# A change to a kernel

A Trainium2 kernel in raw Bass. Each change is traced through the code before it is run; then its result is given, and at the end why.

## The inputs

From the reference program:

~~~python
kernel_name = 'mk_adj_resnorm_d1_adj_r2_423bc6'
~~~

The reference program's inputs, by name, type and shape:

~~~text
x: float32 [16, 512, 384]
adj: float32 [16, 512, 512]
L0_gnn_wq: float32 [384, 384]
L0_gnn_bq: float32 [384]
L0_gnn_wk: float32 [384, 384]
L0_gnn_bk: float32 [384]
L0_gnn_wv: float32 [384, 384]
L0_gnn_bv: float32 [384]
L0_gnn_wo: float32 [384, 384]
L0_gnn_bo: float32 [384]
L0_gnn_w1: float32 [384, 1536]
L0_gnn_b1: float32 [1536]
L0_gnn_w2: float32 [1536, 384]
L0_gnn_b2: float32 [384]
L0_gnn_alpha1: float32 [384]
L0_gnn_gamma1: float32 [384]
L0_gnn_alpha2: float32 [384]
L0_gnn_gamma2: float32 [384]
~~~

## The kernel

This version passes the check below. Parts that the changes do not touch are left out, as marked.

~~~python
from contextlib import ExitStack
import concourse.bass as bass
from concourse import mybir
FP32 = mybir.dt.float32
FP32R = mybir.dt.float32r
ALU = mybir.AluOpType
ACT = mybir.ActivationFunctionType
P = 128
B, N, D = 16, 512, 384
H = 8
DH = D // H
F = 1536
TT = N // P
KT = D // P
JT = F // P
LAST = B - 1
EPS_RMS = 1e-6
EPS_LN = 1e-5
BIG = 3.0e38
DMA = 16
def pieces_of_head(h):
    out, f, end = [], h * DH, (h + 1) * DH
    while f < end:
        t = f // P
        n = min(end, (t + 1) * P) - f
        out.append((t, f - t * P, f - h * DH, n))
        f += n
    return out
def heads_of_tile(t):
    return [h for h in range(H) if any(p[0] == t for p in pieces_of_head(h))]
LO = 64
V_COLS = LO + DH
STACK_DMAS = [2 * len(heads_of_tile(t)) for t in range(KT)]
PAIRS = 2 * H
AHEAD = 3
SIDE = {0: ["k2"], 1: ["v0", "v1"], 2: ["v2", "v3"], 6: ["q0"], 8: ["k0"], 10: ["q1"], 12: ["k1"], 14: ["q2"]}
XT_AT = (2, 3, 4)
PROLOGUE_USES = ["q0", "k0", "q1", "k1", "q2"]
PARTS_HI = {"q": (0, 2), "k": (0,)}
PROJECTIONS = [f"{kind}{t}" for t in range(KT) for kind in "qk"]
SHARED_USES = [s for p in range(PAIRS) for s in ([f"pv{(p // 2 - 1) % H}"] if p % 2 else []) + SIDE.get(p, [])]
assert len(SHARED_USES) % 2 == 0
def left_out(step, b):
    if not isinstance(b, int):
        return False
    return b == 0 and step == "pv7" or b == LAST and step in PROLOGUE_USES
def batch_of(step, b):
    if step == "pv7":
        return b - 1
    return b + 1 if step in PROLOGUE_USES else b
def shared_bank(step, prologue=False):
    return (PROLOGUE_USES if prologue else SHARED_USES).index(step) % 2
def use_before(step, b):
    at = SHARED_USES.index(step)
    for s in SHARED_USES[at % 2:at:2][::-1]:
        if not left_out(s, b):
            return s, batch_of(s, b)
    if isinstance(b, int) and b == 0:
        return PROLOGUE_USES[at % 2::2][-1], 0
    s = [s for s in SHARED_USES[at % 2::2] if not left_out(s, b - 1)][-1]
    return s, batch_of(s, b - 1)
def steps_of(p, b, kinds):
    return [(s, s[:-1], int(s[-1])) for s in SIDE.get(p, []) if s[:-1] in kinds and not left_out(s, b)]
def pair_at(b, p):
    return b + p // PAIRS, p % PAIRS // 2, p % 2
def pairs_of(b, p):
    if isinstance(b, int) and not 0 <= b + p // PAIRS < B:
        return []
    return [pair_at(b, p)]
def wait_past(eng, sem, value):
    if isinstance(value, int) and value <= 0:
        return
    eng.wait_ge(sem, value)
def wait_apart(eng, sem, value, passed):
    if isinstance(value, int):
        wait_past(eng, sem, value)
    else:
        eng.compute_val(value)
        eng.wait_ge(passed, 1)
        eng.wait_ge(sem, value)
class Shared:
    def __init__(self, nc, stack):
        def sb(name, shape, dt=FP32):
            return stack.enter_context(nc.sbuf_tensor(name, shape, dt))
        self.wo_hi = sb("wo_hi", [P, KT, D], FP32R)
        self.wo_lo = sb("wo_lo", [P, KT, D], FP32R)
        self.ctx_a = sb("ctx_a", [P, KT, N])
        self.ctx_b = sb("ctx_b", [P, KT, N])
        self.ctx_loaded = stack.enter_context(nc.semaphore("ctx_loaded"))
        self.ctx_summed = stack.enter_context(nc.semaphore("ctx_summed"))
    def load_context(self, sp, ctx_dram, b):
        for part, buf in enumerate((self.ctx_a, self.ctx_b)):
            sp.dma_start(buf[:, :, :], ctx_dram[b, part].rearrange("(k p) n -> p k n", p=P))\
              .then_inc(self.ctx_loaded, DMA)
    def sum_context(self, pool, b):
        pool.wait_ge(self.ctx_loaded, 2 * DMA * (b + 1))
        for k in range(KT):
            pool.tensor_tensor(self.ctx_a[:, k, :], self.ctx_a[:, k, :], self.ctx_b[:, k, :], ALU.add)\
                .then_inc(self.ctx_summed, 1)
def attention_phase(nc, shared, xT, adj, wq, bqT, wk, bkT, wv, bv, wo, ctx_dram):
    ctx = ExitStack()
    with ctx:
        def sb(name, shape, dt=FP32):
            return ctx.enter_context(nc.sbuf_tensor(name, shape, dt))
        def pb(name, shape):
            return ctx.enter_context(nc.psum_tensor(name, shape, FP32))
        def sem(name):
            return ctx.enter_context(nc.semaphore(name))
# ... lines 109 to 118 left out
        adj_first = sb("adj_first", [P, 2, N])
        probs = sb("probs", [P, 8, N])
        pT_hi = sb("pT_hi", [P, 2, TT, TT, P], FP32R)
        pT_lo = sb("pT_lo", [P, 2, TT, TT, P], FP32R)
# ... lines 123 to 129 left out
        row_sum = sb("row_sum", [P, 2 * TT])
        inv_sum = sb("inv_sum", [P, 2 * TT])
        ps_s = [pb(f"ps_s{i}", [P, N]) for i in range(2)]
        ps_t = [pb(f"ps_t{i}", [P, 2, N]) for i in range(2)]
# ... lines 134 to 153 left out
        logits_ready = sem("logits_ready")
        neg_max_ready = sem("neg_max_ready")
        exp_done = sem("exp_done")
        inv_done = sem("inv_done")
        probs_ready = [sem(f"probs_ready{i}") for i in range(2)]
        transposed = sem("transposed")
        pT_hi_done = sem("pT_hi_done")
        pT_lo_done = sem("pT_lo_done")
        pv_ready = sem("pv_ready")
        ctx_staged = sem("ctx_staged")
        ctx_stored = [sem(f"ctx_stored{i}") for i in range(2)]
        bq_scaled = sem("bq_scaled")
        wo_loaded = sem("wo_loaded")
        wo_hi_done = sem("wo_hi_done")
        wo_split = sem("wo_split")
        wo_raw = shared.ctx_a[:, :, 0:D]
        def score_no(b, h, qt):
            return H * TT * b + TT * h + qt + 1
        def ring(h, qt):
            return (TT * h + qt) % 8
        def pair_no(b, h, pair):
            return 2 * H * b + 2 * h + pair + 1
        def proj_at(kind, t):
            return PROJECTIONS.index(f"{kind}{t}")
        def proj_no(b, kind, t):
            return 2 * KT * b + proj_at(kind, t) + 1
        def proj_hi_no(b, kind, t, parts):
            return 3 * KT * b + sum(len(PARTS_HI[s[0]]) for s in PROJECTIONS[:proj_at(kind, t)]) + parts
        def context_at(b, p):
            return pairs_of(b, p - 2) if p % 2 else []
        block = ctx.enter_context(nc.Block())
        @block.sync
        def _(sp):
            def load_xT(b):
                sp.dma_start(xT_raw[:, :, :], xT[b].rearrange("(k p) n -> p k n", p=P)).then_inc(xT_loaded, DMA)
            def load_adj(tile, b, pair, loaded):
                rows = adj[b, 2 * pair * P:2 * (pair + 1) * P, :]
                sp.dma_start(tile, rows.rearrange("(t p) k -> p t k", p=P)).then_inc(loaded, DMA)
            def load_adj_pair(b, pair):
                wait_apart(sp, logits_ready, score_no(b - 1, H - 1, 2 * pair + 1), zeroed)
                load_adj(adj_s[:, 2 * pair:2 * pair + 2, :], b, pair, adj_loaded[pair])
            def stack_projection(b, kind, t, earlier):
                if not isinstance(earlier, int) or earlier >= 0:
                    wait_apart(sp, scores_ready, score_no(earlier, heads_of_tile(t)[-1], TT - 1), zeroed)
                wait_apart(sp, proj_lo, proj_no(b, kind, t), zeroed)
                sp.wait_ge(proj_hi, proj_hi_no(b, kind, t, len(PARTS_HI[kind])))
                for h in heads_of_tile(t):
                    for tile, src, dst, n in pieces_of_head(h):
                        if tile != t:
                            continue
                        for part, row in enumerate((dst, DH + dst)):
                            if kind == "q":
                                to = q_both[row:row + n, h, :, :]
                                part_of = stage[kind][src:src + n, part:part + 2, :]
                            else:
                                to, part_of = k_hl[row:row + n, h, :], stage[kind][src:src + n, part, :]
                            sp.dma_start(to.bitcast(FP32), part_of.bitcast(FP32)).then_inc(stacked[kind][t], DMA)
            def store_context(b, h):
                sp.wait_ge(ctx_staged, H * b + h + 1)
                for part, row in enumerate((0, LO)):
                    sp.dma_start(ctx_dram[b, part, h * DH:(h + 1) * DH, :],
                                 ctx_stage[row:row + DH, h % 2, :]).then_inc(ctx_stored[h % 2], DMA)
            def batch(b, last=False):
                for p in range(PAIRS):
                    if p == 0 and not last:
                        sp.wait_ge(xT_split, KT * (b + 1))
                        load_xT(b + 1)
                    if p == 1 and not last:
                        wait_apart(sp, logits_ready, score_no(b, 0, 1), zeroed)
                        load_adj(adj_first[:, :, :], b + 1, 0, adj_first_loaded)
                    if p == 1 and last:
                        sp.wait_ge(wo_split, 1)
                        for par in range(2):
                            sp.wait_ge(ctx_stored[par], 2 * DMA * H // 2)
                        shared.load_context(sp, ctx_dram, 0)
                    if p in (11, 12) and not last:
                        load_adj_pair(b + 1, p - 11)
                    for step, kind, t in steps_of(p - 1, b, "qk"):
                        of = batch_of(step, b)
                        stack_projection(of, kind, t, of - 1)
                    for of, h, _ in context_at(b, p):
                        store_context(of, h)
            wide = probs[:, :, :].rearrange("p a n -> p (a n)")
            for i, (n, w) in enumerate((("q", wq), ("k", wk), ("v", wv))):
                sp.dma_start(wide[:, i * KT * D:(i + 1) * KT * D].rearrange("p (k n) -> p k n", k=KT),
                             w.rearrange("(k p) n -> p k n", p=P)).then_inc(w_loaded[n], DMA)
                if n == "q":
                    load_xT(0)
                    sp.dma_start(bq_c[:, :], bqT).then_inc(consts_loaded, DMA)
                    sp.dma_start(bk_c[:, :], bkT).then_inc(consts_loaded, DMA)
            sp.wait_ge(zeroed, 1)
            sp.dma_start(bv_c[0:DH, :], bv).then_inc(consts_loaded, DMA)
            load_adj(adj_first[:, :, :], 0, 0, adj_first_loaded)
            load_adj(adj_s[:, 2:4, :], 0, 1, adj_loaded[1])
            load_adj(adj_s[:, 0:2, :], 0, 0, adj_loaded[0])
            sp.dma_start(wo_raw, wo.rearrange("(k p) d -> p k d", p=P)).then_inc(wo_loaded, DMA)
            for step in PROLOGUE_USES:
                stack_projection(0, step[0], int(step[1]), -1)
            batch(0)
            with sp.Fori(1, LAST) as b:
                batch(b)
            batch(LAST, last=True)
            store_context(LAST, H - 1)
            for par in range(2):
                sp.wait_ge(ctx_stored[par], 2 * DMA * B * H // 2)
        @block.gpsimd
        def _(pool):
            def xT_low(b, k):
                wait_apart(pool, xT_hi_done, KT * b + k + 1, consts_ready)
                pool.tensor_tensor(xT_lo[:, k, :], xT_raw[:, k, :], xT_hi[:, k, :].bitcast(FP32),
                                   ALU.subtract).then_inc(xT_split, 1)
            def normalise(b, h, pair):
                at = ring(h, 2 * pair + 1)
                wait_apart(pool, inv_done, pair_no(b, h, pair), consts_ready)
                pool.tensor_scalar(probs[:, at, :], probs[:, at, :], inv_sum[:, at:at + 1], None,
                                   ALU.mult).then_inc(probs_ready[1], 1)
            def batch(b, last=False):
                for p in range(PAIRS):
                    for pair in pairs_of(b, p + AHEAD - 1):
                        normalise(*pair)
                    if p in XT_AT and not last:
                        xT_low(b + 1, p - XT_AT[0])
                    if p == 6 and last:
                        shared.sum_context(pool, 0)
            pool.memset(bv_c[:, :], 0.0).then_inc(zeroed, 1)
            pool.memset(v_s[:, :, :, DH:LO].bitcast(FP32), 0.0).then_inc(consts_ready, 1)
            pool.memset(ident[:, :], 0.0).then_inc(consts_ready, 1)
            pool.wait_ge(consts_ready, 2)
            pool.affine_select(out=ident[:, :], in_=ident[:, :], compare_op=ALU.not_equal, fill=1.0,
                               base=0, pattern=[[-1, P]], channel_multiplier=1).then_inc(consts_ready, 1)
            for k in range(KT):
                xT_low(0, k)
            pool.wait_ge(wo_loaded, DMA)
            pool.tensor_copy(shared.wo_hi[:, :, :], wo_raw).then_inc(wo_hi_done, 1)
            pool.wait_ge(wo_hi_done, 1)
            pool.tensor_tensor(shared.wo_lo[:, :, :], wo_raw, shared.wo_hi[:, :, :].bitcast(FP32), ALU.subtract)\
                .then_inc(wo_split, 1)
            for p in range(AHEAD - 1):
                normalise(0, p // 2, p % 2)
            batch(0)
            with pool.Fori(1, LAST) as b:
                batch(b)
            batch(LAST, last=True)
        @block.scalar
        def _(act):
            def project_hi(b, kind, t, bank):
                act.wait_ge(proj_ready, proj_no(b, kind, t))
                if t > 0:
                    act.wait_ge(stacked[kind][t - 1], DMA * STACK_DMAS[t - 1] * (b + 1))
                else:
                    wait_past(act, stacked[kind][KT - 1], DMA * STACK_DMAS[KT - 1] * b)
                bias = bq_c if kind == "q" else bk_c
                nc.scalar.activation(stage[kind][:, 0, :], ps_g[bank][:, :], ACT.Identity,
                                     bias=bias[:, t:t + 1]).then_inc(proj_hi, 1)
                if kind == "q":
                    act.wait_ge(proj_hi, proj_hi_no(b, kind, t, 1))
                    nc.scalar.activation(stage[kind][:, 2, :], stage[kind][:, 0, :].bitcast(FP32), ACT.Copy)\
                      .then_inc(proj_hi, 1)
            def xT_high(b, k):
                act.wait_ge(xT_loaded, DMA * (b + 1))
                wait_past(act, v_ready, TT * b)
                nc.scalar.activation(xT_hi[:, k, :], xT_raw[:, k, :], ACT.Copy).then_inc(xT_hi_done, 1)
            def v_hi(b, kt):
                act.wait_ge(v_ready, TT * b + kt + 1)
                wait_past(act, pv_ready, H * b)
                nc.scalar.activation(v_s[:, kt, :, 0:DH],
                                     ps_g[shared_bank(f"v{kt}")][:, 0:D].rearrange("p (h d) -> p h d", h=H),
                                     ACT.Copy)\
                  .then_inc(v_hi_done, 1)
            def exponent(b, h, qt):
                at = ring(h, qt)
                act.wait_ge(neg_max_ready, pair_no(b, h, qt // 2))
                nc.scalar.activation(probs[:, at, :], probs[:, at, :], ACT.Exp,
                                     bias=neg_max[:, at:at + 1], accum_out=row_sum[:, at:at + 1])\
                  .then_inc(exp_done, 1)
            def pT_high(b, h, pair):
                act.wait_ge(transposed, pair_no(b, h, pair))
                wait_past(act, pv_ready, H * b + h - 1)
                nc.scalar.activation(pT_hi[:, h % 2, 2 * pair:2 * pair + 2, :, :],
                                     ps_t[pair][:, :, :].rearrange("p q (k i) -> p q k i", k=TT), ACT.Copy)\
                  .then_inc(pT_hi_done, 1)
            def stage_context(b, h):
                act.wait_ge(pv_ready, H * b + h + 1)
                wait_past(act, ctx_stored[h % 2], 2 * DMA * (H // 2 * b + h // 2))
                bank = shared_bank(f"pv{h}")
                nc.scalar.activation(ctx_stage[0:V_COLS, h % 2, :], ps_g[bank][0:V_COLS, :], ACT.Identity,
                                     bias=bv_c[0:V_COLS, h:h + 1]).then_inc(ctx_staged, 1)
            def batch(b, last=False):
                for p in range(PAIRS):
                    for of, h, pair in pairs_of(b, p - 1):
                        pT_high(of, h, pair)
                    for of, h, pair in pairs_of(b, p + AHEAD):
                        exponent(of, h, 2 * pair)
                        exponent(of, h, 2 * pair + 1)
                    for of, h, _ in context_at(b, p):
                        stage_context(of, h)
                    for step, kind, t in steps_of(p, b, ("v", "q", "k")):
                        if kind == "v":
                            v_hi(b, t)
                        else:
                            project_hi(batch_of(step, b), kind, t, shared_bank(step))
                    if p in XT_AT and not last:
                        xT_high(b + 1, p - XT_AT[0])
            for k in range(KT):
                xT_high(0, k)
            act.wait_ge(consts_loaded, 3 * DMA)
            act.wait_ge(consts_ready, 3)
            act.wait_ge(bq_scaled, 1)
            def prologue_hi(step):
                project_hi(0, step[0], int(step[1]), shared_bank(step, prologue=True))
            for step in PROLOGUE_USES[:-1]:
                prologue_hi(step)
            for p in range(AHEAD):
                for qt in range(2 * (p % 2), 2 * (p % 2) + 2):
                    exponent(0, p // 2, qt)
            prologue_hi(PROLOGUE_USES[-1])
            batch(0)
            with act.Fori(1, LAST) as b:
                batch(b)
            batch(LAST, last=True)
            pT_high(LAST, H - 1, 1)
            stage_context(LAST, H - 1)
        @block.vector
        def _(dve):
            def project_lo(b, kind, t, bank):
                dve.wait_ge(proj_hi, proj_hi_no(b, kind, t, 1))
                bias = bq_c if kind == "q" else bk_c
                nc.vector.scalar_tensor_tensor(out=stage[kind][:, 1, :], in0=ps_g[bank][:, :],
                                               scalar=bias[:, t:t + 1], in1=stage[kind][:, 0, :].bitcast(FP32),
                                               op0=ALU.add, op1=ALU.subtract).then_inc(proj_lo, 1)
            def v_lo(b, kt):
                dve.wait_ge(v_hi_done, TT * b + kt + 1)
                nc.vector.tensor_tensor(v_s[:, kt, :, LO:V_COLS],
                                        ps_g[shared_bank(f"v{kt}")][:, 0:D].rearrange("p (h d) -> p h d", h=H),
                                        v_s[:, kt, :, 0:DH].bitcast(FP32), ALU.subtract).then_inc(v_lo_done, 1)
            def logits(b, h, pair):
                for qt in (2 * pair, 2 * pair + 1):
                    at = ring(h, qt)
                    rows = adj_first[:, qt, :] if h == 0 and pair == 0 else adj_s[:, qt, :]
                    wait_apart(dve, scores_ready, score_no(b, h, qt), consts_loaded)
                    if h == 0 and pair == 0:
                        wait_apart(dve, adj_first_loaded, DMA * (b + 1), consts_loaded)
                    elif h == 0 or h == 1 and pair == 0:
                        wait_apart(dve, adj_loaded[pair], DMA * (b + 1), consts_loaded)
                    wait_apart(dve, transposed, pair_no(b, h, pair) - 4, consts_loaded)
                    nc.vector.tensor_tensor_reduce(out=probs[:, at, :], in0=ps_s[qt % 2][:, :],
                                                   in1=rows, scale=1.0, scalar=-BIG,
                                                   op0=ALU.add, op1=ALU.max,
                                                   accum_out=row_max[:, at:at + 1]).then_inc(logits_ready, 1)
            def negate_max(b, h, pair):
                at = ring(h, 2 * pair)
                dve.wait_ge(logits_ready, score_no(b, h, 2 * pair + 1))
                nc.vector.tensor_scalar(neg_max[:, at:at + 2], row_max[:, at:at + 2], -1.0, None, ALU.mult)\
                    .then_inc(neg_max_ready, 1)
            def invert_sum(b, h, pair):
                at = ring(h, 2 * pair)
                dve.wait_ge(exp_done, score_no(b, h, 2 * pair + 1))
                nc.vector.reciprocal(inv_sum[:, at:at + 2], row_sum[:, at:at + 2]).then_inc(inv_done, 1)
            def normalise(b, h, pair):
                at = ring(h, 2 * pair)
                dve.wait_ge(inv_done, pair_no(b, h, pair))
                nc.vector.tensor_scalar(probs[:, at, :], probs[:, at, :], inv_sum[:, at:at + 1], None,
                                        ALU.mult).then_inc(probs_ready[0], 1)
            def pT_low(b, h, pair):
                dve.wait_ge(pT_hi_done, pair_no(b, h, pair))
                s = slice(2 * pair, 2 * pair + 2)
                nc.vector.tensor_tensor(pT_lo[:, h % 2, s, :, :].rearrange("p q k i -> p (q k i)"),
                                        ps_t[pair][:, :, :].rearrange("p q n -> p (q n)"),
                                        pT_hi[:, h % 2, s, :, :].rearrange("p q k i -> p (q k i)").bitcast(FP32),
                                        ALU.subtract).then_inc(pT_lo_done, 1)
            def batch(b, last=False):
                for p in range(PAIRS):
                    for ahead in pairs_of(b, p + AHEAD):
                        logits(*ahead)
                    for pair in pairs_of(b, p + AHEAD - 1):
                        invert_sum(*pair)
                    for ahead in pairs_of(b, p + AHEAD):
                        negate_max(*ahead)
                    for step, kind, t in steps_of(p - 1, b, "qk"):
                        project_lo(batch_of(step, b), kind, t, shared_bank(step))
                    for pair in pairs_of(b, p - 1):
                        pT_low(*pair)
                    for pair in pairs_of(b, p + AHEAD - 1):
                        normalise(*pair)
                    for _, _, kt in steps_of(p, b, "v"):
                        v_lo(b, kt)
            wide = probs[:, :, :].rearrange("p a n -> p (a n)")
            steps = 0
            for i, n in enumerate("qkv"):
                w_raw = wide[:, i * KT * D:(i + 1) * KT * D]
                dve.wait_ge(w_loaded[n], DMA)
                if n == "q":
                    nc.vector.tensor_scalar(w_raw, w_raw, DH ** -0.5, None, ALU.mult).then_inc(w_step, 1)
                    steps += 1
                    dve.wait_ge(w_step, steps)
                hi, lo = (w[n][:, :, :].rearrange("p k n -> p (k n)") for w in (w_hi, w_lo))
                nc.vector.tensor_copy(hi, w_raw).then_inc(w_step, 1)
                steps += 1
                dve.wait_ge(w_step, steps)
                nc.vector.tensor_tensor(lo, w_raw, hi.bitcast(FP32), ALU.subtract).then_inc(w_ready[n], 1)
                if n == "k":
                    dve.wait_ge(consts_loaded, 3 * DMA)
                    nc.vector.tensor_scalar(bq_c[:, :], bq_c[:, :], DH ** -0.5, None, ALU.mult)\
                        .then_inc(bq_scaled, 1)
            dve.wait_ge(bq_scaled, 1)
            dve.wait_ge(w_ready["v"], 1)
            def prologue_lo(step):
                project_lo(0, step[0], int(step[1]), shared_bank(step, prologue=True))
            for step in PROLOGUE_USES[:-1]:
                prologue_lo(step)
            for p in range(AHEAD):
                logits(0, p // 2, p % 2)
                negate_max(0, p // 2, p % 2)
            prologue_lo(PROLOGUE_USES[-1])
            for p in range(AHEAD - 1):
                invert_sum(0, p // 2, p % 2)
                normalise(0, p // 2, p % 2)
            batch(0)
            with dve.Fori(1, LAST) as b:
                batch(b)
            batch(LAST, last=True)
            pT_low(LAST, H - 1, 1)
        @block.tensor
        def _(pe):
            def wait_for_bank(step, b):
                user, of = use_before(step, b)
                kind, no = user[:-1], int(user[-1])
                if kind == "v":
                    pe.wait_ge(v_lo_done, TT * of + no + 1)
                elif kind == "pv":
                    pe.wait_ge(ctx_staged, H * of + no + 1)
                else:
                    pe.wait_ge(proj_lo, proj_no(of, kind, no))
            def three_passes(out, pairs, done):
                n = 0
                for (a_hi, a_lo), (b_hi, b_lo) in pairs:
                    for lhsT, rhs in ((a_hi, b_hi), (a_hi, b_lo), (a_lo, b_hi)):
                        last = nc.tensor.matmul(out, lhsT=lhsT, rhs=rhs, start=(n == 0),
                                                stop=(n == 3 * len(pairs) - 1))
                        n += 1
                last.then_inc(done, 1)
            def project(b, kind, t, bank):
                cols = slice(t * P, (t + 1) * P)
                three_passes(ps_g[bank][:, :],
                             [((w_hi[kind][:, k, cols], w_lo[kind][:, k, cols]),
                               (xT_hi[:, k, :], xT_lo[:, k, :])) for k in range(KT)], proj_ready)
            def project_v(b, kt):
                toks = slice(kt * P, (kt + 1) * P)
                three_passes(ps_g[shared_bank(f"v{kt}")][:, 0:D],
                             [((xT_hi[:, k, toks], xT_lo[:, k, toks]),
                               (w_hi["v"][:, k, :], w_lo["v"][:, k, :])) for k in range(KT)], v_ready)
            def scores(b, h, qt):
                if qt == 0:
                    for t, *_ in pieces_of_head(h):
                        pe.wait_ge(stacked["q"][t], DMA * STACK_DMAS[t] * (b + 1))
                        pe.wait_ge(stacked["k"][t], DMA * STACK_DMAS[t] * (b + 1))
                wait_past(pe, logits_ready, score_no(b, h, qt) - 2)
                toks = slice(qt * P, (qt + 1) * P)
                nc.tensor.matmul(ps_s[qt % 2][:, :], lhsT=q_both[:, h, 0, toks], rhs=k_hl[:, h, :],
                                 start=True, stop=False)
                nc.tensor.matmul(ps_s[qt % 2][:, :], lhsT=q_both[:, h, 1, toks], rhs=k_hl[:, h, :],
                                 start=False, stop=True).then_inc(scores_ready, 1)
            def transpose_probs(b, h, pair):
                for i in range(2):
                    pe.wait_ge(probs_ready[i], pair_no(b, h, pair))
                wait_past(pe, pT_lo_done, pair_no(b, h, pair) - 2)
                for j in range(2):
                    for kt in range(TT):
                        last = nc.tensor.transpose(ps_t[pair][:, j, kt * P:(kt + 1) * P],
                                                   probs[:, ring(h, 2 * pair + j), kt * P:(kt + 1) * P],
                                                   ident[:, :])
                last.then_inc(transposed, 1)
            def attend(b, h):
                if h == 0:
                    pe.wait_ge(v_lo_done, TT * b + TT)
                pe.wait_ge(pT_lo_done, pair_no(b, h, 1))
                out = ps_g[shared_bank(f"pv{h}")][0:V_COLS, :]
                for kt in range(TT):
                    v_head = v_s[:, kt, h, :]
                    for part, pT in enumerate((pT_hi[:, h % 2], pT_lo[:, h % 2])):
                        last = nc.tensor.matmul(out, lhsT=v_head, rhs=pT[:, :, kt, :],
                                                start=(kt == 0 and part == 0), stop=(kt == TT - 1 and part == 1))
                last.then_inc(pv_ready, 1)
            def batch(b, last=False):
                for p in range(PAIRS):
                    for of, h, pair in pairs_of(b, p + AHEAD):
                        scores(of, h, 2 * pair)
                        scores(of, h, 2 * pair + 1)
                    transpose_probs(b, p // 2, p % 2)
                    for of, h, _ in context_at(b, p):
                        wait_for_bank(f"pv{h}", b)
                        attend(of, h)
                    for step, kind, t in steps_of(p, b, ("v", "q", "k")):
                        wait_for_bank(step, b)
                        if kind == "v":
                            project_v(b, t)
                        else:
                            of = batch_of(step, b)
                            if t == 0 and kind == "q":
                                pe.wait_ge(xT_split, KT * (of + 1))
                            project(of, kind, t, shared_bank(step))
            pe.wait_ge(consts_ready, 3)
            pe.wait_ge(xT_split, KT)
            def prologue_project(i):
                step = PROLOGUE_USES[i]
                pe.wait_ge(w_ready[step[0]], 1)
                if i >= 2:
                    pe.wait_ge(proj_lo, i - 1)
                project(0, step[0], int(step[1]), shared_bank(step, prologue=True))
            for i in range(len(PROLOGUE_USES) - 1):
                prologue_project(i)
            for p in range(AHEAD):
                for qt in range(2 * (p % 2), 2 * (p % 2) + 2):
                    scores(0, p // 2, qt)
            prologue_project(len(PROLOGUE_USES) - 1)
            pe.wait_ge(w_ready["v"], 1)
            batch(0)
            with pe.Fori(1, LAST) as b:
                batch(b)
            batch(LAST, last=True)
            wait_for_bank("pv7", B)
            attend(LAST, H - 1)
def feed_forward_phase(nc, shared, x, ctx_dram, bo, w1, b1T, w2, b2, alpha1, gamma1, alpha2, gamma2, out):
    ctx = ExitStack()
    with ctx:
        def sb(name, shape, dt=FP32):
            return ctx.enter_context(nc.sbuf_tensor(name, shape, dt))
        def pb(name, shape):
            return ctx.enter_context(nc.psum_tensor(name, shape, FP32))
        def sem(name):
            return ctx.enter_context(nc.semaphore(name))
        BUFS = 3
        wo_hi, wo_lo, ctx_a = shared.wo_hi, shared.wo_lo, shared.ctx_a
        w1_hi = sb("w1_hi", [P, KT, F], FP32R)
        w1_lo = sb("w1_lo", [P, KT, F], FP32R)
        w2_hi = sb("w2_hi", [P, JT, D], FP32R)
        w2_lo = sb("w2_lo", [P, JT, D], FP32R)
        ctx_hi = sb("ctx_hi", [P, KT, N], FP32R)
        ctx_lo = sb("ctx_lo", [P, KT, N], FP32R)
        x1 = sb("x1", [P, TT, D])
        x1T_hi = sb("x1T_hi", [P, KT, N], FP32R)
        x1T_lo = sb("x1T_lo", [P, KT, N], FP32R)
        hidden = sb("hidden", [P, BUFS, N])
        h_hi = sb("h_hi", [P, JT, N], FP32R)
        h_lo = sb("h_lo", [P, JT, N], FP32R)
        y = sb("y", [P, TT, D])
        z = sb("z", [P, TT, D])
        squares = [sb(f"squares{i}", [P, D], mybir.dt.bfloat16) for i in range(2)]
        b1_c = sb("b1_c", [P, JT])
        bo_b = sb("bo_b", [P, D])
        b2_b = sb("b2_b", [P, D])
        alpha1_b = sb("alpha1_b", [P, D])
        gamma1_b = sb("gamma1_b", [P, D])
        alpha2_b = sb("alpha2_b", [P, D])
        gamma2_b = sb("gamma2_b", [P, D])
        ident = sb("ident2", [P, P])
        minus_half = sb("minus_half", [P, TT])
        sum_sq = [sb(f"sum_sq{i}", [P, TT]) for i in range(2)]
        mean_sq = [sb(f"mean_sq{i}", [P, TT]) for i in range(2)]
        rms = [sb(f"rms{i}", [P, TT]) for i in range(2)]
        stats = sb("stats", [P, TT, 6])
        mean_var = sb("mean_var", [P, TT, 2])
        var_eps = sb("var_eps", [P, TT])
        inv_std = sb("inv_std", [P, TT])
        ps_h = [pb(f"ps_h{i}", [P, N]) for i in range(BUFS)]
        ps_x = [pb(f"ps_x{i}", [P, N]) for i in range(KT)]
        ps_y = [pb(f"ps_y{i}", [P, N]) for i in range(2)]
        chunk_loaded = [sem(f"chunk_loaded{i}") for i in range(6)]
        chunk_hi = sem("chunk_hi")
        chunk_lo = sem("chunk_lo")
        consts_loaded = sem("consts2_loaded")
        consts_ready = sem("consts2_ready")
        ctx_summed = shared.ctx_summed
        ctx_hi_done = sem("ctx_hi_done")
        ctx_split = sem("ctx_split")
        x1_rows_loaded = sem("x1_rows_loaded")
        xbo_ready = sem("xbo_ready")
        wo_ready = sem("wo_ready")
        resid1_ready = sem("resid1_ready")
        squared1 = sem("squared1")
        mean1_ready = sem("mean1_ready")
        rms1_ready = sem("rms1_ready")
        scaled1 = sem("scaled1")
        x1_ready = sem("x1_ready")
        x1_transposed = sem("x1_transposed")
        x1T_hi_done = sem("x1T_hi_done")
        x1T_lo_done = sem("x1T_lo_done")
        up_ready = sem("up_ready")
        hidden_ready = sem("hidden_ready")
        first_consts_loaded = sem("first_consts_loaded")
        h_hi_done = sem("h_hi_done")
        h_lo_done = sem("h_lo_done")
# ... lines 646 to 661 left out
        def flat(a):
            return a.rearrange("p a b -> p (a b)")
        JC = JT // 3
        CHUNKS = []
# ... lines 666 to 671 left out
        CHUNK_BEFORE = {3: 0, 4: 1, 5: 4}
        CHUNK_AT = {2: 3, 5: 4, 8: 5}
        CTX_AT = {3: 0, 4: 1, 5: 2}
        WO_AT = {8: 0, 9: 1, 10: 2, 11: 3}
        block = ctx.enter_context(nc.Block())
        @block.sync
        def _(sp):
            def rows(ap):
                return ap.rearrange("(t p) d -> p t d", p=P)
            def load_chunk(i):
                if i in CHUNK_BEFORE:
                    sp.wait_ge(chunk_lo, CHUNK_BEFORE[i] + 1)
                buf, src, _, _ = CHUNKS[i]
                if len(src.shape) == 3:
                    buf = buf.rearrange("p (a b) -> p a b", b=src.shape[2])
                sp.dma_start(buf, src).then_inc(chunk_loaded[i], DMA)
            def load_z_rows(b):
                sp.dma_start(z[:, :, :], rows(x[b])).then_inc(z_rows_loaded, DMA)
            def load_x1_rows(b):
                sp.dma_start(x1[:, :, :], rows(x[b])).then_inc(x1_rows_loaded, DMA)
            def store(b, t):
                sp.wait_ge(out_ready, TT * b + t + 1)
                sp.dma_start(out[b, t * P:(t + 1) * P, :], z[:, t, :]).then_inc(out_stored, DMA)
            def batch(b, first=False, last=False):
                if not last:
                    sp.wait_ge(ctx_split, KT * (b + 1))
                    shared.load_context(sp, ctx_dram, b + 1)
                if not first:
                    for t in (TT - 2, TT - 1):
                        store(b - 1, t)
                    wait_apart(sp, out_stored, DMA * TT * b, consts_loaded)
                    load_z_rows(b)
                if not last:
                    wait_apart(sp, xb2_ready, TT * (b + 1), consts_loaded)
                    wait_apart(sp, x1_transposed, KT * (b + 1), consts_loaded)
                    load_x1_rows(b + 1)
                if first:
                    load_chunk(5)
                    sp.wait_ge(chunk_lo, 6)
                    load_z_rows(b)
                for t in (0, 1):
                    store(b, t)
            load_x1_rows(0)
            load_chunk(0)
            for tile, vector in ((bo_b, bo), (alpha1_b, alpha1), (gamma1_b, gamma1)):
                sp.dma_start(tile[:, :], vector.partition_broadcast(P)).then_inc(first_consts_loaded, DMA)
            load_chunk(1)
            load_chunk(2)
            sp.dma_start(b1_c[:, :], b1T).then_inc(consts_loaded, DMA)
            for tile, vector in ((b2_b, b2), (alpha2_b, alpha2), (gamma2_b, gamma2)):
                sp.dma_start(tile[:, :], vector.partition_broadcast(P)).then_inc(consts_loaded, DMA)
            load_chunk(3)
            load_chunk(4)
# ... lines 725 to 732 left out
        def _(pool):
            def power(n, b, t, squared, mean_ready, done):
                wait_apart(pool, squared, TT * b + t + 1, consts_ready)
                pool.tensor_scalar(mean_sq[n][:, t:t + 1], sum_sq[n][:, t:t + 1], 1.0 / D, EPS_RMS,
                                   ALU.mult, ALU.add).then_inc(mean_ready, 1)
                pool.wait_ge(mean_ready, TT * b + t + 1)
                pool.tensor_tensor(rms[n][:, t:t + 1], mean_sq[n][:, t:t + 1], minus_half[:, t:t + 1], ALU.pow)\
                    .then_inc(done, 1)
            def inverse_std(b, t):
                wait_apart(pool, aggregated, TT * b + t + 1, consts_ready)
                pool.tensor_scalar(var_eps[:, t:t + 1], mean_var[:, t, 1:2], EPS_LN, None, ALU.add)\
                    .then_inc(var_ready, 1)
                pool.wait_ge(var_ready, TT * b + t + 1)
                pool.tensor_tensor(inv_std[:, t:t + 1], var_eps[:, t:t + 1], minus_half[:, t:t + 1], ALU.pow)\
                    .then_inc(inv_std_ready, 1)
            def add_bo(b):
                pool.wait_ge(x1_rows_loaded, DMA * (b + 1))
                for t in range(TT):
                    pool.tensor_tensor(x1[:, t, :], x1[:, t, :], bo_b[:, :], ALU.add).then_inc(xbo_ready, 1)
            def first_norm(b):
                def add_gamma(t):
                    pool.wait_ge(scaled1, TT * b + t + 1)
                    pool.tensor_tensor(x1[:, t, :], x1[:, t, :], gamma1_b[:, :], ALU.add).then_inc(x1_ready, 1)
                for t in range(TT):
                    power(0, b, t, squared1, mean1_ready, rms1_ready)
                    if t > 0:
                        add_gamma(t - 1)
                add_gamma(TT - 1)
            def batch(b, first=False, last=False):
                if not first:
                    inverse_std(b - 1, TT - 1)
                if not last:
                    shared.sum_context(pool, b + 1)
                if first:
                    pool.wait_ge(chunk_lo, W1_CHUNKS + 1)
                else:
                    pool.wait_ge(summed, TT * b)
                for t in range(TT):
                    pool.tensor_tensor(y[:, t, :], x1[:, t, :], b2_b[:, :], ALU.add).then_inc(xb2_ready, 1)
                if not last:
                    add_bo(b + 1)
                pool.wait_ge(z_rows_loaded, DMA * (b + 1))
                for t in range(TT):
                    pool.tensor_tensor(z[:, t, :], z[:, t, :], gamma2_b[:, :], ALU.add).then_inc(xg_ready, 1)
                if not last:
                    first_norm(b + 1)
                for t in range(TT):
                    power(1, b, t, squared2, mean2_ready, rms2_ready)
                    if t > 0:
                        inverse_std(b, t - 1)
# ... lines 783 to 797 left out
        def _(act):
            def split_chunk(i):
                act.wait_ge(chunk_loaded[i], DMA)
                nc.scalar.activation(CHUNKS[i][2], CHUNKS[i][0], ACT.Copy).then_inc(chunk_hi, 1)
            def context_high(b, k):
                act.wait_ge(ctx_summed, KT * b + k + 1)
                wait_past(act, wo_ready, TT * b)
                nc.scalar.activation(ctx_hi[:, k, :], ctx_a[:, k, :], ACT.Copy).then_inc(ctx_hi_done, 1)
            def square(n, b, t, rows, ready, squared):
                act.wait_ge(ready, TT * b + t + 1)
                wait_past(act, squared, TT * b + t)
                nc.scalar.activation(squares[n][:, :], rows[:, t, :], ACT.Square,
                                     accum_out=sum_sq[n][:, t:t + 1]).then_inc(squared, 1)
            def x1T_high(b, k):
                act.wait_ge(x1_transposed, KT * b + k + 1)
                wait_past(act, up_ready, JT * b)
                nc.scalar.activation(x1T_hi[:, k, :], ps_x[k][:, :], ACT.Copy).then_inc(x1T_hi_done, 1)
            def batch(b, first=False, last=False):
                for j in range(JT):
                    act.wait_ge(up_ready, JT * b + j + 1)
                    wait_past(act, h_lo_done, JT * b + j + 1 - BUFS)
                    nc.scalar.activation(hidden[:, j % BUFS, :], ps_h[j % BUFS][:, :], ACT.Silu,
                                         bias=b1_c[:, j:j + 1]).then_inc(hidden_ready, 1)
                    if first and j in CHUNK_AT:
                        split_chunk(CHUNK_AT[j])
                    if not last and j in CTX_AT:
                        context_high(b + 1, CTX_AT[j])
                    if not last and j - 1 in WO_AT:
                        square(0, b + 1, WO_AT[j - 1], x1, resid1_ready, squared1)
                if not last:
                    square(0, b + 1, TT - 1, x1, resid1_ready, squared1)
                for t in range(TT):
                    square(1, b, t, y, resid2_ready, squared2)
                    if t == 1 and not last:
                        for k in range(KT):
                            x1T_high(b + 1, k)
# ... lines 834 to 847 left out
            batch(LAST, last=True)
        @block.vector
        def _(dve):
            def split_chunk(i):
                buf, _, hi, lo = CHUNKS[i]
                dve.wait_ge(chunk_hi, i + 1)
                nc.vector.tensor_tensor(lo, buf, hi.bitcast(FP32), ALU.subtract).then_inc(chunk_lo, 1)
            def context_low(b, k):
                dve.wait_ge(ctx_hi_done, KT * b + k + 1)
                nc.vector.tensor_tensor(ctx_lo[:, k, :], ctx_a[:, k, :], ctx_hi[:, k, :].bitcast(FP32),
                                        ALU.subtract).then_inc(ctx_split, 1)
            def first_residual(b, t):
                dve.wait_ge(wo_ready, TT * b + t + 1)
                dve.wait_ge(xbo_ready, TT * b + t + 1)
                nc.vector.tensor_tensor(x1[:, t, :], ps_x[t % 2][:, 0:D], x1[:, t, :], ALU.add)\
                    .then_inc(resid1_ready, 1)
            def first_scale(b, t):
                dve.wait_ge(rms1_ready, TT * b + t + 1)
                nc.vector.scalar_tensor_tensor(out=x1[:, t, :], in0=x1[:, t, :], scalar=rms[0][:, t:t + 1],
                                               in1=alpha1_b[:, :], op0=ALU.mult, op1=ALU.mult)\
                    .then_inc(scaled1, 1)
            def x1T_low(b, k):
                dve.wait_ge(x1T_hi_done, KT * b + k + 1)
                nc.vector.tensor_tensor(x1T_lo[:, k, :], ps_x[k][:, :], x1T_hi[:, k, :].bitcast(FP32),
                                        ALU.subtract).then_inc(x1T_lo_done, 1)
            def second_residual(b, t):
                dve.wait_ge(down_ready, TT * b + t + 1)
                dve.wait_ge(xb2_ready, TT * b + t + 1)
                nc.vector.tensor_tensor(y[:, t, :], ps_y[t % 2][:, 0:D], y[:, t, :], ALU.add)\
                    .then_inc(resid2_ready, 1)
            def second_norm(b, t):
                dve.wait_ge(rms2_ready, TT * b + t + 1)
                nc.vector.scalar_tensor_tensor(out=y[:, t, :], in0=y[:, t, :], scalar=rms[1][:, t:t + 1],
                                               in1=alpha2_b[:, :], op0=ALU.mult, op1=ALU.mult)\
                    .then_inc(scaled2, 1)
                dve.wait_ge(xg_ready, TT * b + t + 1)
                dve.wait_ge(scaled2, TT * b + t + 1)
                nc.vector.tensor_tensor(z[:, t, :], y[:, t, :], z[:, t, :], ALU.add).then_inc(summed, 1)
                dve.wait_ge(summed, TT * b + t + 1)
                nc.vector.bn_stats(stats[:, t, :], z[:, t, :]).then_inc(stats_done, 1)
                wait_apart(dve, stats_done, TT * b + t + 1, consts_loaded)
                nc.vector.bn_aggr(mean_var[:, t, :], stats[:, t, :]).then_inc(aggregated, 1)
            def finish(b, t):
                dve.wait_ge(inv_std_ready, TT * b + t + 1)
                nc.vector.tensor_scalar(z[:, t, :], z[:, t, :], mean_var[:, t, 0:1], inv_std[:, t:t + 1],
                                        ALU.subtract, ALU.mult).then_inc(out_ready, 1)
            def batch(b, first=False, last=False):
                for j in range(JT):
                    if j == 0:
                        wait_past(dve, down_ready, TT * b)
                    dve.wait_ge(hidden_ready, JT * b + j + 1)
                    nc.vector.tensor_copy(h_hi[:, j, :], hidden[:, j % BUFS, :]).then_inc(h_hi_done, 1)
                    dve.wait_ge(h_hi_done, JT * b + j + 1)
                    nc.vector.tensor_tensor(h_lo[:, j, :], hidden[:, j % BUFS, :], h_hi[:, j, :].bitcast(FP32),
                                            ALU.subtract).then_inc(h_lo_done, 1)
                    if first and j in CHUNK_AT:
                        split_chunk(CHUNK_AT[j])
                    if j == 1 and not first:
                        second_norm(b - 1, TT - 1)
                        finish(b - 1, TT - 2)
                    if j == 3 and not first:
                        finish(b - 1, TT - 1)
                    if not last and j in CTX_AT:
                        context_low(b + 1, CTX_AT[j])
                    if not last and j - 1 in WO_AT:
                        first_residual(b + 1, WO_AT[j - 1])
                        if WO_AT[j - 1] > 0:
                            first_scale(b + 1, WO_AT[j - 1] - 1)
                if not last:
                    first_residual(b + 1, TT - 1)
                    first_scale(b + 1, TT - 2)
                    first_scale(b + 1, TT - 1)
                for t in range(TT):
                    second_residual(b, t)
                    if t >= 1:
                        second_norm(b, t - 1)
                    if t >= 2:
                        finish(b, t - 2)
                    if t == 1 and not last:
                        for k in range(KT):
                            x1T_low(b + 1, k)
# ... lines 929 to 951 left out
            def three_passes(out_ps, pairs, done):
                n = 0
                for (a_hi, a_lo), (b_hi, b_lo) in pairs:
                    for lhsT, rhs in ((a_hi, b_hi), (a_hi, b_lo), (a_lo, b_hi)):
                        last = nc.tensor.matmul(out_ps, lhsT=lhsT, rhs=rhs, start=(n == 0),
                                                stop=(n == 3 * len(pairs) - 1))
                        n += 1
                last.then_inc(done, 1)
            def project_out(b, t):
                if t < 2:
                    wait_past(pe, x1T_lo_done, KT * b)
                else:
                    pe.wait_ge(resid1_ready, TT * b + t - 1)
                toks = slice(t * P, (t + 1) * P)
                three_passes(ps_x[t % 2][:, 0:D],
                             [((ctx_hi[:, k, toks], ctx_lo[:, k, toks]), (wo_hi[:, k, :], wo_lo[:, k, :]))
                              for k in range(KT)], wo_ready)
            def transpose_x1(b):
                pe.wait_ge(x1_ready, TT * (b + 1))
                pe.wait_ge(resid1_ready, TT * (b + 1))
                for k in range(KT):
                    for t in range(TT):
                        last = nc.tensor.transpose(ps_x[k][:, t * P:(t + 1) * P], x1[:, t, k * P:(k + 1) * P],
                                                   ident[:, :])
                    last.then_inc(x1_transposed, 1)
            def batch(b, first=False, last=False):
                pe.wait_ge(x1T_lo_done, KT * (b + 1))
                for j in range(JT):
                    wait_past(pe, hidden_ready, JT * b + j + 1 - BUFS)
                    cols = slice(j * P, (j + 1) * P)
                    three_passes(ps_h[j % BUFS][:, :],
                                 [((w1_hi[:, k, cols], w1_lo[:, k, cols]), (x1T_hi[:, k, :], x1T_lo[:, k, :]))
                                  for k in range(KT)], up_ready)
                    if not last and j in WO_AT:
                        if WO_AT[j] == 0:
                            pe.wait_ge(ctx_split, KT * (b + 2))
                        project_out(b + 1, WO_AT[j])
                if first:
                    pe.wait_ge(chunk_lo, len(CHUNKS))
                for t in range(TT):
                    wait_past(pe, resid2_ready, TT * b + t + 1 - 2)
                    toks = slice(t * P, (t + 1) * P)
                    n = 0
                    for j in range(JT):
                        if t == 0:
                            pe.wait_ge(h_lo_done, JT * b + j + 1)
                        for lhsT, rhs in ((h_hi[:, j, toks], w2_hi[:, j, :]), (h_hi[:, j, toks], w2_lo[:, j, :]),
                                          (h_lo[:, j, toks], w2_hi[:, j, :])):
                            end = nc.tensor.matmul(ps_y[t % 2][:, 0:D], lhsT=lhsT, rhs=rhs, start=(n == 0),
                                                   stop=(n == 3 * JT - 1))
                            n += 1
                    end.then_inc(down_ready, 1)
                    if t == 1 and not last:
                        transpose_x1(b + 1)
# ... lines 1006 to 1015 left out
def transformer_layer(nc, x, xT, adj, wq, bqT, wk, bkT, wv, bv, wo, bo, w1, b1T, w2, b2,
                      alpha1, gamma1, alpha2, gamma2, out):
    ctx_dram = nc.dram_tensor("ctx_dram", (B, 2, D, N), FP32, kind="Internal").ap()
    with ExitStack() as stack:
        shared = Shared(nc, stack)
        attention_phase(nc, shared, xT, adj, wq, bqT, wk, bkT, wv, bv, wo, ctx_dram)
        feed_forward_phase(nc, shared, x, ctx_dram, bo, w1, b1T, w2, b2, alpha1, gamma1, alpha2, gamma2, out)
def kernel(x, adj, **layer):
# ... lines 1024 to 1028 left out
    def per_partition(v, tiles):
        return v.reshape(tiles, -1).T
# ... lines 1031 to 1039 left out
    for name, a in ins:
        arrays[f"in_{name}"] = _np.ascontiguousarray(a)
        args.append(nc.dram_tensor(f"in_{name}", a.shape, mybir.dt.from_np(a.dtype), kind="ExternalInput").ap())
    args.append(nc.dram_tensor("out_0", (B, N, D), FP32, kind="ExternalOutput").ap())
# ... lines 1044 to 1047 left out
~~~

## The check

Each version is built for the chip and then run in the instruction-level simulator with its race detector on. The run must end, and the outputs must be finite and agree with the reference within bounds. A version can fail by a data race, a semaphore race, a deadlock, NaN or inf, wrong values, a read of memory that it has not written, or a refusal by the build. The simulator fills memory that was never written with NaN and refuses most reads of bytes that still belong to an earlier tile. The race detector takes semaphore waits and drains, with what follows from them, as order. Queue order serves between TensorE's matmuls and transposes, except in the row-tile case below; on another engine it does not order a compute instruction's write after an earlier compute instruction's read, whatever the distance. It also counts as data races, when nothing orders them, two engines on one PSUM bank and 32-partition quadrant, reads included; two matmuls from different row tiles of one tiling mode into one bank and quadrant; and two Pool instructions in which different Q7 cores both read or both write the same 16 partitions, the cores being counted from each operand's start partition. A wait on an engine's compute instruction covers its earlier compute instructions. Most reads of SBUF or PSUM bytes last written under another tensor's name are refused, padding included.

## Change 1, to the kernel above

~~~diff
--- before.py
+++ after.py
@@ -326,6 +326,11 @@
                 nc.scalar.activation(probs[:, at, :], probs[:, at, :], ACT.Exp,
                                      bias=neg_max[:, at:at + 1], accum_out=row_sum[:, at:at + 1])\
                   .then_inc(exp_done, 1)
+            def normalise(b, h, pair):
+                at = ring(h, 2 * pair)
+                act.wait_ge(inv_done, pair_no(b, h, pair))
+                nc.scalar.activation(probs[:, at, :], probs[:, at, :], ACT.Copy, scale=inv_sum[:, at:at + 1])\
+                  .then_inc(probs_ready[0], 1)
             def pT_high(b, h, pair):
                 act.wait_ge(transposed, pair_no(b, h, pair))
                 wait_past(act, pv_ready, H * b + h - 1)
@@ -342,6 +347,8 @@
                 for p in range(PAIRS):
                     for of, h, pair in pairs_of(b, p - 1):
                         pT_high(of, h, pair)
+                    for pair in pairs_of(b, p + AHEAD - 1):
+                        normalise(*pair)
                     for of, h, pair in pairs_of(b, p + AHEAD):
                         exponent(of, h, 2 * pair)
                         exponent(of, h, 2 * pair + 1)
@@ -366,6 +373,8 @@
             for p in range(AHEAD):
                 for qt in range(2 * (p % 2), 2 * (p % 2) + 2):
                     exponent(0, p // 2, qt)
+                if p < AHEAD - 1:
+                    normalise(0, p // 2, p % 2)
             prologue_hi(PROLOGUE_USES[-1])
             batch(0)
             with act.Fori(1, LAST) as b:
@@ -409,11 +418,6 @@
                 at = ring(h, 2 * pair)
                 dve.wait_ge(exp_done, score_no(b, h, 2 * pair + 1))
                 nc.vector.reciprocal(inv_sum[:, at:at + 2], row_sum[:, at:at + 2]).then_inc(inv_done, 1)
-            def normalise(b, h, pair):
-                at = ring(h, 2 * pair)
-                dve.wait_ge(inv_done, pair_no(b, h, pair))
-                nc.vector.tensor_scalar(probs[:, at, :], probs[:, at, :], inv_sum[:, at:at + 1], None,
-                                        ALU.mult).then_inc(probs_ready[0], 1)
             def pT_low(b, h, pair):
                 dve.wait_ge(pT_hi_done, pair_no(b, h, pair))
                 s = slice(2 * pair, 2 * pair + 2)
@@ -433,8 +437,6 @@
                         project_lo(batch_of(step, b), kind, t, shared_bank(step))
                     for pair in pairs_of(b, p - 1):
                         pT_low(*pair)
-                    for pair in pairs_of(b, p + AHEAD - 1):
-                        normalise(*pair)
                     for _, _, kt in steps_of(p, b, "v"):
                         v_lo(b, kt)
             wide = probs[:, :, :].rearrange("p a n -> p (a n)")
@@ -464,10 +466,9 @@
             for p in range(AHEAD):
                 logits(0, p // 2, p % 2)
                 negate_max(0, p // 2, p % 2)
+                if p > 0:
+                    invert_sum(0, (p - 1) // 2, (p - 1) % 2)
             prologue_lo(PROLOGUE_USES[-1])
-            for p in range(AHEAD - 1):
-                invert_sum(0, p // 2, p % 2)
-                normalise(0, p // 2, p % 2)
             batch(0)
             with dve.Fori(1, LAST) as b:
                 batch(b)
~~~

### Trace

1. The diff, hunk by hunk.
- Scalar block: a new `normalise(b, h, pair)`. It waits `inv_done` >= `pair_no`, scales `probs[:, ring(h, 2*pair), :]` in place by `inv_sum[:, at:at+1]`, and increments `probs_ready[0]`.
- Scalar `batch`: the call for pair p+2 sits between `pT_high` (p-1) and `exponent` (p+3).
- Scalar prologue: after the exponents of pairs 0 and 1, `normalise(0, p // 2, p % 2)`.
- Vector block: its `normalise` definition goes, with its `inv_done` wait.
- Vector `batch`: the call goes.
- Vector prologue: `invert_sum` of pair p-1 moves into the logits loop for p = 1, 2, ahead of `prologue_lo(PROLOGUE_USES[-1])`. The two vector normalise calls go.

2. Operand legality. The new instruction is `ACT.Copy` with fp32 SBUF input and output and `scale=inv_sum[:, at:at+1]`, a [128,1] pointer. The Trainium skill's ScalarE page gives `func(scale * in + bias)` with scale as an immediate or a per-partition pointer, and it lists copy among the cheap functions present in every table set. Bias stays at its default. Input and output are the same exact region, one element to one element. No PSUM is touched. The result is exp × 1/sum, the value the vector multiply gave.

3. Does the Scalar engine read its own `probs` and `exponent` output safely? Issue order is not relied on. `invert_sum` waits `exp_done` >= `score_no(b, h, 2*pair+1)`, then increments `inv_done`, which `normalise` waits for. Pair 0: `exp_done` reaches 2, `inv_done` reaches 1, and the wait is 1. Pair 2 of batch 0 (h=1, pair=0): `pair_no` = 2+0+1 = 3, and `exp_done` is required at 4+1+1 = 6, so all three pairs are exponentiated. Both the data and `inv_sum` are ordered by this chain.

4. Who else touches those bytes? The Pool `normalise` uses the odd slot `ring(h, 2*pair+1)`, and the Scalar engine the even one. For pair 0 these are slots 1 and 0. Both engines read different columns of `inv_sum`, neither writes it. `transpose_probs` waits for both `probs_ready` semaphores at `pair_no`.

5. Is slot reuse safe now that the reader and writer moved to another engine? The ring has 8 slots, four pairs. Logits of pair 4 (h=2, pair 0) have `pair_no` 5 and wait `transposed` >= 1. PE raised that after `probs_ready[0]` >= 1, which is the Scalar normalise of pair 0. So the DVE write of slot 0 follows it. In a middle batch, b=5, h=0, pair 0: `pair_no` = 81, the wait is 77, which is pair 76 in zero-based count, four earlier. The distance is exact.

6. Can `invert_sum` overwrite `inv_sum` columns that the Scalar engine still reads? `invert_sum` of pair 4 follows the logits of pair 4 on DVE, whose wait on `transposed` >= 1 already covers both normalisers of pair 0. It also waits `exp_done` >= 10, and those exponents follow normalise of pair 0 on the Scalar queue; a wait there covers earlier instructions. Two lines close this.

7. Did other buffers lean on the removed DVE instruction?
- `neg_max`: pair 4's `negate_max` writes columns that `exponent` of pair 0 read. The chain `transposed` <- `probs_ready[0]` <- Scalar normalise comes after that exponent, so it is ordered.
- `row_sum`: `exponent` of pair 4 waits `neg_max_ready` >= 5, a DVE instruction after `invert_sum` of pair 0.
- `row_max` is DVE-only, written by logits and read by `negate_max`. Reuse of its columns at pair 4 follows `transposed` >= 1, which rests on `exp_done` and so on `neg_max_ready` of pair 0.
- `ps_t` and `pT_hi`/`pT_lo` keep their own waits.

8. Prologue deadlock? Scalar: exponents 0, normalise 0 (needs `inv_done` 1), exponents 1, normalise 1 (needs 2), exponents 2, then q2. DVE: logits 0, negate 0; logits 1, negate 1, invert 0 (needs `exp_done` 2); logits 2, negate 2, invert 1 (needs `exp_done` 4). Invert 0 needs only exponents before normalise 0. Invert 1 needs exponents 1, which need negate 1 and normalise 0, both already available. Exponents 2 need negate 2, already ahead of invert 1. PE scores of pairs 0 to 2 need `logits_ready` and the stacked tiles of heads 0 and 1, both in tile 0 (features 0..95), not any Scalar normalise. `prologue_lo` of q2 waits for Scalar `prologue_hi`, which waits for neither later DVE work. No cycle.

9. Steady batch deadlock? At trip p the Scalar engine now waits for `invert_sum` of pair p+2. On DVE this sits after logits p+3 and before `negate_max` p+3. The very next Scalar item, `exponent` p+3, already waits for that `negate_max`, so the new wait asks for nothing later in DVE order. Between `pT_high` and `exponent` the Scalar queue performs nothing another engine needs first: `pT_high` p-1 is still ahead of the new wait. `invert_sum` p+2 needs exponents p+2, issued at Scalar trip p-1. For p=0 of batch 0: `inv_done` >= 3, needing `exp_done` 6 from the prologue.

10. The last batch, where exponents run out. `pairs_of(15, p + 3)` is empty from p=13. At p=13 normalise handles pair 15, `pair_no` = 240+14+1+1 = 256. DVE trip 13 has no logits and runs `invert_sum` first, needing `exp_done` 512, from Scalar trip 12. DVE trip 12 ends after `pT_low` of pair 11, which needs `pT_high` at Scalar trip 12, already before. At p=14 and 15 both engines skip. Would PE wait for ever? Transpose of pair 15 needs `probs_ready[0]` >= 256; that is met.

11. Counts and semaphore ownership. `probs_ready[0]` gets 2 in the prologue, 16 per batch for batches 0 to 14, and 14 in the last: 2+240+14 = 256, one per pair. Only the Scalar engine increments it; only DVE increments `inv_done`. Waits are monotone, and no clear is added. Lines 109 to 118 and 123 to 153 are partly left out; `inv_sum`, `inv_done` and `probs_ready` are printed.

12. Weight staging. The weights staged through `wide` reach slots 0 to 6 of `probs`, and DVE finishes the weight splits before logits of pair 0. The Scalar normalise is downstream of those logits.

13. Weighing. No fault was met. The riskiest new access is the Scalar in-place scaling of `probs` with DVE-written `inv_sum`; `act.wait_ge(inv_done, pair_no(b, h, pair))` closes its reads, and the `transposed` wait in `logits` closes reuse. The remaining doubt is the builder's treatment of a pointer scale on Copy and of one more symbolic wait per trip. The forecast is a pass.

Verdict before the run: it passes the check (chance of passing: 92 in 100).

### Result

The version passed the check.

## Why change 1 passed

A near version deadlocked:

~~~text
DeadlockException: Deadlock detected!
simulate(): machine quiescent with 36 timeline(s) still parked — deadlock:
  core 0 I-101: parked on SemWait { wait: SyncWait { sync_type: semaphore, id: 120, ant_name: Some("proj_lo"), wait_mode: sem_ge_imm, wait_value: Some(5), wait_reg: None }, receive_overhead_ns: 0 }
  core 0 I-1529: parked on SemWait { wait: SyncWait { sync_type: semaphore, id: 119, ant_name: Some("proj_hi"), wait_mode: sem_ge_imm, wait_value: Some(7), wait_reg: None }, receive_overhead_ns: 7 }
[cut]
~~~

From that version to this one:

~~~diff
--- before.py
+++ after.py
@@ -467,7 +467,7 @@
                 logits(0, p // 2, p % 2)
                 negate_max(0, p // 2, p % 2)
+                if p > 0:
+                    invert_sum(0, (p - 1) // 2, (p - 1) % 2)
             prologue_lo(PROLOGUE_USES[-1])
-            for p in range(AHEAD - 1):
-                invert_sum(0, p // 2, p % 2)
             batch(0)
             with dve.Fori(1, LAST) as b:
~~~

The break point is the prologue. The Scalar queue now holds `normalise(0, 0, 0)`, which waits `inv_done` >= 1, ahead of `prologue_hi(PROLOGUE_USES[-1])`. On Vector, `prologue_lo(PROLOGUE_USES[-1])` waits for `proj_hi_no(0, "q", 2, 1)` = 2+1+2+1+1 = 7.

The near version ran `invert_sum` only after that `prologue_lo`. Scalar waited for `inv_done`, the q2 activation that raises `proj_hi` to 7 stood behind it, and Vector waited for 7 with the reciprocal behind it. The message's I-1529, parked on `proj_hi` 7, fits that Vector wait. I-101, parked on `proj_lo` 5, is likely the sync queue's q2 `stack_projection`, a consequence. The printed part shows no park on `inv_done`; that half comes from the code.

Here `invert_sum(0, (p - 1) // 2, (p - 1) % 2)` inside the logits loop issues both reciprocals before `prologue_lo`. They need `exp_done` 2 and 4, and those exponents need only earlier `negate_max` results and, for the second, the first normalise. The rule, from the code: on each in-order queue, nothing that a wait needs may sit behind a wait that needs this queue's later work.

In the loop, `invert_sum` of p+2 precedes `negate_max` of p+3, which the next `exponent` awaits anyway. Slot reuse is held by `wait_apart(dve, transposed, pair_no(b, h, pair) - 4, consts_loaded)`, downstream of `probs_ready[0]`.

The trace in hindsight. The forecast was right. Step 8 decided it: it interleaved both prologues, placed inverts 0 and 1 against the Scalar normalises, and kept q2's `prologue_lo` after them. That is the cycle the near version fell into. Steps 5 and 6 closed slot and `inv_sum` reuse, and step 11's count 2+240+14 = 256 recounts correctly. The result settles step 13's doubt about a pointer scale on Copy and the added symbolic wait, for build and simulator only; a chip was not run. Step 11 noted the left-out lines, but no finding rested on them.

To carry over. When an operation moves to another engine's in-order queue, interleave both queues through the prologue as well as the loop, and check that the producer of its new wait is not behind a wait for something the moved operation now delays.
